# A change to a kernel

A Trainium2 kernel in raw Bass. Each change is traced through the code before it is run; then its result is given, and at the end why.

## The inputs

From the reference program:

~~~python
kernel_name = 'mk_gnn_preln_d2_gnn_r8_45eb65'
~~~

The reference program's inputs, by name, type and shape:

~~~text
x: float32 [12500, 64]
src: int32 [200000]
dst: int32 [200000]
edge_attr_64: float32 [200000, 64]
L0_gnn_W1l: float32 [64, 64]
L0_gnn_W1r: float32 [64, 64]
L0_gnn_b1: float32 [64]
L0_gnn_W2l: float32 [64, 64]
L0_gnn_W2r: float32 [64, 64]
L0_gnn_b2: float32 [64]
L1_gnn_W1: float32 [192, 64]
L1_gnn_b1: float32 [64]
L1_gnn_W2: float32 [64, 64]
L1_gnn_b2: float32 [64]
~~~

## The kernel

This version passes the check below. Parts that the changes do not touch are left out, as marked.

~~~python
from contextlib import ExitStack
import concourse.bass as bass
from concourse import mybir
P = 128
N = 12500
E = 200000
D = 64
D1 = D + 1
BT = 30
BE = BT * P
NB = -(-E // BE)
FULL = E // BE
REST = E - FULL * BE
W = P
W_SHIFT = 7
WINDOWS = N // W + 1
ROWS = WINDOWS * W
# ... lines 18 to 20 left out
SW = 2 * W
SW_SHIFT = 8
SRC_WINDOWS = -(-N // SW)
GU = 7
NG = SRC_WINDOWS // GU
SLOTS = SRC_WINDOWS * P
RING_ROWS = SLOTS + BE
NONE = 16384
STEPS = ((0, 2), (2, 4), (4, 6), (6, 7))
FETCHED = 2
ET = 6
ES = BT // ET
# ... lines 33 to 36 left out
CH = 8
ZC = 1264
PT = 10
PIECES = BT // PT
AT = 9
QUAD = 4
# ... lines 43 to 56 stand in the diff
AX = mybir.AxisListType.X
F32 = mybir.dt.float32
BF16 = mybir.dt.bfloat16
# ... lines 60 to 64 left out
class Own:
    def __init__(self, nc, own, name):
        self.nc, self.own, self.name, self.all = nc, own, name, []
    def tmp(self, s, shape, dt=F32):
        return self.own.enter_context(self.nc.sbuf_tensor(f"{self.name}_{s}", shape, dt))
    def psum(self, s, shape, dt=F32):
        return self.own.enter_context(self.nc.psum_tensor(f"{self.name}_{s}", shape, dt))
# ... lines 72 to 83 left out
def wait_alone(eng, sem, value):
    if not isinstance(value, int):
        value = eng.to_reg(value)
    eng.wait_ge(sem, 1)
    eng.wait_ge(sem, value)
# ... lines 89 to 92 left out
def in_rings(eng, count, ring, body, rounds=1):
# ... lines 94 to 113 left out
        part = slice(i * n, (i + 1) * n)
# ... lines 115 to 121 left out
        part = slice(i * n, (i + 1) * n)
# ... lines 123 to 142 left out
    def __init__(self, k, o):
        self.parts = 7
        self.square = k.own
        self.sum, self.var, self.root, self.rough, self.fix = (o.tmp(t, [P, WINDOWS]) for t in ("sum", "var", "root", "rough", "fix"))
        self.step, self.centred, self.squared, self.var_ready, self.root_ready = o.sems("step", "centred", "squared", "var_ready", "root_ready")
def constants(nc, ctx, k):
    def sb(name, shape, dt=F32):
        return ctx.enter_context(nc.sbuf_tensor(name, shape, dt))
    def dram(name, shape, dt=F32):
        return nc.dram_tensor(name, shape, dt).ap()
    def sem(name):
        return ctx.enter_context(nc.semaphore(name))
    k.got_landed = several(NG, sem, "got_landed")
    k.missed_landed = {name: [sem(f"{name}_{what}_landed") for what in ("got", "other", "attr")] for name in ("missed1", "missed2", "missed3")}
    k.ident = sb("ident", [P, P])
# ... lines 158 to 163 left out
    k.node_of = sb("node_of", [P, 2])
# ... lines 165 to 181 left out
    k.parts = sb("parts", [P, WINDOWS, PARTS, D], BF16)
# ... lines 183 to 185 left out
    k.slot_rows = dram("slot_rows", [NB, SLOTS], BF16)
# ... lines 187 to 212 left out
        half = len(tile_groups)
# ... lines 214 to 218 left out
        blocks_made, blocks_stored, offset_landed, row_landed, zeros_stored, w_turned, step, d_rows_made, d_rows_stored = o.sems(
            "blocks_made", "blocks_stored", "offset_landed", "row_landed", "zeros_stored", "w_turned", "step", "d_rows_made", "d_rows_stored")
# ... lines 221 to 379 left out
    def __init__(self, k, rows, index, edge_attr):
        self.k, self.rows, self.index = k, rows, index
        self.attr = edge_attr[0:FULL * BE, :].rearrange("(p t) d -> p t d", t=ET)
        self.loaded, self.tiles = 0, 0
    def load(self, eng, upto):
        while self.loaded < min(upto, EARLY_LAST):
            if self.loaded >= EARLY_BUFS:
                self.wait_chunk(eng, self.loaded - EARLY_BUFS)
            self.load_to(eng, self.loaded, self.rows[self.loaded % EARLY_BUFS])
            self.loaded += 1
    def load_to(self, eng, c, rows):
        at = (ES * FIRST_EARLY + c) * P
# ... lines 392 to 397 left out
        pool.indirect_dma_start(self.k.early_sorted, bass.IndirectOffsetOnAxis(ap=index, axis=0),
                                rows[:, t, :], None).then_inc(self.k.early_scattered[c % EARLY_BUFS], 16)
    def scatter(self, pool, tiles):
        for at in range(self.tiles, min(self.tiles + tiles, EARLY_LAST * ET)):
            self.send(pool, at // ET, at % ET, self.rows[at // ET % EARLY_BUFS], self.index[:, at:at + 1])
            self.tiles = at + 1
# ... lines 404 to 407 left out
    def __init__(self, nc, own, k):
        o = Own(nc, own, "early")
        self.k = k
        self.pairs = [(e, min(e + 2, EARLY)) for e in range(0, EARLY, 2)]
        self.dst_rows = o.tmp("dst_rows", [2 * SRC_WINDOWS, len(self.pairs), P], BF16)
        self.turn_ps = o.psum("turn_ps", [P, 1024], BF16)
        self.index_made, self.turned, self.kept, self.stored = o.sems("index_made", "turned", "kept", "stored")
        own.callback(o.clear)
# ... lines 416 to 448 left out
        staged, turned, h_t_ready, product, kept = o.sems("staged", "turned", "h_t_ready", "product", "kept")
# ... lines 450 to 593 left out
class Sorting:
    def __init__(self, k, o):
        self.k = k
        self.member, self.planes = o.tmp("member", [P, BT, SRC_COLS], BF16), o.tmp("planes", [P, BT, 2, SRC_COLS], BF16)
        self.number = pair(o.tmp, "number", [P, 3, BT, QUAD], BF16)
        self.earlier, self.tile_rows = o.tmp("earlier", [BT, SRC_WINDOWS], BF16), o.tmp("tile_rows", [BT, BT, P], BF16)
        self.ranks = o.tmp("ranks", [P, BT, SRC_WINDOWS], BF16)
        self.rank, self.rank_quads, self.rank_of = o.tmp("rank", [P, BT]), o.tmp("rank_quads", [P, BT, QUAD], BF16), o.tmp("rank_of", [P, NB, BT], BF16)
        self.missed = o.tmp("missed", [P, 1])
        self.hot = o.tmp("slot_hot", [P, BT, P], BF16)
        self.slot_now = o.tmp("slot_now", [P, SRC_WINDOWS], BF16)
        self.row = o.tmp("slot_row", [SRC_WINDOWS, P], BF16)
        self.count_ps, self.rank_ps, self.slot_ps = o.psum("count_ps", [P, 512]), o.psum("rank_ps", [P, 512]), o.psum("slot_ps", [P, 512])
        self.row_ps = o.psum("row_ps", [P, 1024], BF16)
        self.numbered, self.member_made, self.planes_made, self.counted, self.earlier_kept, self.ranked, self.ranks_kept, self.chosen_made = o.sems(
            "numbered", "member_made", "planes_made", "counted", "earlier_kept", "ranked", "ranks_kept", "chosen_made")
        self.rank_taken, self.rank_kept, self.rank_spread, self.hot_made, self.scattered, self.slots_taken, self.row_turned, self.row_made = o.sems(
            "rank_taken", "rank_kept", "rank_spread", "slot_hot_made", "scattered", "slots_taken", "row_turned", "row_made")
        self.tables_made, self.row_stored, self.missed_summed, self.step = o.sems("tables_made", "row_stored", "missed_summed", "sort_step")
# ... lines 613 to 628 left out
        made = dve.tensor_tensor(self.planes[:, :, i, :].rearrange("p t (n q) -> p t n q", q=QUAD), self.member[:].rearrange("p t (n q) -> p t n q", q=QUAD),
                                 wide(self.number[h][:, 1 + i], 2, shape), ALU.mult)
# ... lines 631 to 653 left out
        to = self.rank_ps[:, 0:PT * SRC_WINDOWS].rearrange("p (t w) -> p t w", w=SRC_WINDOWS)
# ... lines 655 to 685 left out
    def scatter(self, pe, c, n, j):
        if j == 0:
            pe.wait_ge(self.planes_made, c + 1)
            if n >= 1:
                pe.wait_ge(self.slots_taken, c)
        pe.wait_ge(self.hot_made, PIECES * c + j + 1)
        to = self.slot_ps[:, 0:2 * SRC_WINDOWS].rearrange("p (i w) -> p i w", i=2)
        for t in range(j * PT, (j + 1) * PT):
            mm = pe.matmul(to, self.hot[:, t, :], self.planes[:, t, :, 0:SRC_WINDOWS], start=(t == 0), stop=(t == BT - 1))
        if j == PIECES - 1:
            mm.then_inc(self.scattered, 1)
# ... lines 697 to 723 left out
        for i, part in enumerate((slice(0, n), slice(n, NB))):
# ... lines 725 to 729 left out
    def count_missed(self, dve):
        flags = self.planes[:].rearrange("p t i w -> p (t i w)")[:, 0:NB * BT]
        dve.wait_ge(self.scattered, NB)
# ... lines 733 to 738 left out
        pe.wait_ge(self.step, 10)
        pe.matmul(self.rank_ps[0:1, 0:1], self.missed[:], self.k.iota[:, 1:2], start=True, stop=True).then_inc(self.missed_summed, 1)
def conv(nc, k, name, sorting):
# ... lines 742 to 748 stand in the diff
        assert all(len(s) == ns for s in steps) and 2 * bs % banks == 0 and bs % bufs == 0
        s = Sorting(k, o) if sorting else None
        home = (0, 1, 2, 0, 1, 2, 1) if sorting else (0, 1, 2, 3, 0, 1, 2)
        hot_t, hot_d = several(max(home) + 1, o.tmp, "hot_t", [P, 2, most], BF16), several(max(home) + 1, o.tmp, "hot_d", [P, GU, SW], BF16)
        lane = home if sorting else tuple(range(NG))
        since, since_row = ([min(n for n in range(1, NG + 1) if of[g - n] == of[g]) for g in range(NG)] for of in (home, lane))
        slot_row = several(max(lane) + 1, o.tmp, "slot_row", [P, most], BF16)
# ... lines 756 to 762 left out
        got, index = [o.tmp(f"got{g}", [P, n, PARTS * D + 2], BF16) for g, n in enumerate(fetched)], pair(o.tmp, "index", [P, NG, FETCHED], U32)
        got_landed, done = k.got_landed, 0 if sorting else NB
# ... lines 765 to 772 left out
        landed = several(NG, o.sem, "landed")
        begun, hot_t_made, hot_d_made, expanded, copied, reduced, summed, dst_ready, moved, added = o.sems(
            "begun", "hot_t_made", "hot_d_made", "expanded", "copied", "reduced", "summed", "dst_ready", "moved", "added")
# ... lines 776 to 799 left out
        def _(sp):
            def load(b, n):
                if sorting:
                    s.store_row(sp, b)
                    sp.wait_ge(s.row_stored, 16 * (b + 1))
                for g in range(NG):
                    if n >= 1 or g >= since_row[g]:
                        sp.wait_ge(hot_t_made, NG * b + g - since_row[g] + 1)
                    n_cols = (GU - fetched[g]) * P
                    sp.dma_start(slot_row[lane[g]][:, 0:n_cols], k.slot_rows[bass.ds(b, 1), g * GU * P:g * GU * P + n_cols].to_broadcast([P, n_cols])).then_inc(landed[g], 16)
            def clear_early(e):
                to = k.early_sorted[bass.ds(RING_ROWS * e, SLOTS), :].rearrange("(p r) d -> p (r d)", p=P)
# ... lines 812 to 815 left out
            if sorting:
# ... lines 817 to 819 left out
                with sp.Fori(1 + EARLY, NB) as b:
                    load(b, MANY)
                sp.wait_ge(zeros_stored, 16 * EARLY)
            else:
                to = k.sorted.rearrange("(p r) d -> p (r d)", p=P)
                pieces = RB * RING_ROWS * D // P // ZC
                for b in range(1, NB):
# ... lines 827 to 834 stand in the diff
            pool.memset(k.acc[:], 0.0).then_inc(begun, 1)
            if sorting:
                pool.tensor_copy(s.tile_rows[:], wide(k.ident_b[0:BT, 0:BT], 2, [BT, BT, P])).then_inc(s.tables_made, 1)
            pool.memset(zero[:], 0.0).then_inc(zero_made, 1)
            def number_rows(b, h, n):
# ... lines 840 to 845 left out
                pool.tensor_copy(index[h][:], row_no[:]).then_inc(index_made, 1)
            def fetch(b, h, n):
# ... lines 848 to 850 left out
                for g in range(NG):
                    if n >= 1:
                        wait_alone(pool, reduced, NG * (b - 1) + g + 1)
                    for f in range(fetched[g]):
                        at = FETCHED - fetched[g] + f
                        pool.indirect_dma_start(got[g][:, f, 0:PARTS * D], None, k.parts_table, bass.IndirectOffsetOnAxis(ap=index[h][:, g, at:at + 1], axis=0)).then_inc(got_landed[g], 16)
# ... lines 857 to 860 left out
            if sorting:
                with pool.Fori(1, NB // 2) as i:
                    for h in range(2):
                        fetch(2 * i + h, h, MANY)
# ... lines 865 to 871 stand in the diff
            def expand(b, h, n, i):
                g, (u0, u1) = i // ns, steps[i // ns][i % ns]
                if i % ns == 0:
                    pe.wait_ge(hot_t_made, NG * b + g + 1)
                if n >= 1 or i >= 2:
                    pe.wait_ge(copied, bs * b + i - 1)
                for u in range(u0, u1):
                    at = (u - u0) * PARTS * D
                    for v in range(2):
                        mm = pe.matmul(rows_ps[(bs * h + i) % banks][:, at:at + PARTS * D], hot_t[home[g]][:, v, u * P:(u + 1) * P],
                                       k.parts[:, 2 * (GU * g + u) + v].rearrange("p i d -> p (i d)"), start=(v == 0), stop=(v == 1))
                mm.then_inc(expanded, 1)
            def reduce(b, h, n, i):
                g, (u0, u1) = i // ns, steps[i // ns][i % ns]
                if i % ns == 0:
                    pe.wait_ge(hot_d_made, NG * b + g + 1)
                if i == 0 and n >= 2:
                    pe.wait_ge(summed, b - 1)
                here = [(u, rows[i % bufs][:, u - u0, 0:wide_cols]) for u in range(u0, u1)]
                if i % ns == ns - 1 and fetched[g]:
                    pe.wait_ge(got_landed[g], 16 * fetched[g] * (done + b + 1))
                    here += [(GU - fetched[g] + f, got[g][:, f, 0:wide_cols]) for f in range(fetched[g])]
                for u, row in here:
                    for v in range(2):
                        mm = pe.matmul(sums[h][:, v * wide_cols:(v + 1) * wide_cols], hot_d[home[g]][:, u, v * P:(v + 1) * P], row,
                                       start=(i == 0 and u == 0 and v == 0), stop=(i == bs - 1 and u == GU - 1), skip_group_check=True)
                if i % ns == ns - 1:
                    mm.then_inc(reduced, 1)
            def move(b, n):
                pe.wait_ge(summed, b + 1)
                if n >= 1:
                    pe.wait_ge(added, b)
                to = [moved_ps[:, v * cols:(v + 2) * cols] for v in range(2)]
                of = block_sum[:, :, 0:cols]
                pe.matmul(to[0].rearrange("p (v d) -> p v d", v=2), moved_to[:, 0:P], of, start=True, stop=False, skip_group_check=True)
                pe.matmul(to[1].rearrange("p (v d) -> p v d", v=2), moved_to[:, P:SW], of, start=False, stop=True, skip_group_check=True).then_inc(moved, 1)
# ... lines 908 to 1000 left out
        def _(dve):
# ... lines 1002 to 1079 left out
            in_turn(dve, first, second)
            take(NB - 1, (NB - 1) % 2, MANY)
            add(NB - 1, MANY)
# ... lines 1083 to 1092 stand in the diff
        self.q = j if isinstance(b, int) and b == 0 else ES * b + j - (ES - 1)
        self.times = b if j else b + 1
class Slot:
    def __init__(self, part, next_part, group, turned, number=None):
        self.part, self.next_part, self.turned, self.number = part, next_part, turned, number
        self.ahead, self.now, self.one_back, self.two_back, self.before = (group(d) for d in (1, 0, -1, -2, -NG))
def wait_positive(eng, sem, value):
    if not isinstance(value, int) or value > 0:
        eng.wait_ge(sem, value)
def sum_edges(nc, k, edge_attr):
    with ExitStack() as own:
# ... lines 1104 to 1107 left out
        home, home_of_part = (0, 1, 2, 0, 1, 2, 1), (0, 1, 0, 1, 0)
        since = [min(n for n in range(1, NG + 1) if home[g - n] == home[g]) for g in range(NG)]
        since_part = [min(n for n in range(1, ES + 1) if home_of_part[j - n] == home_of_part[j]) for j in range(ES)]
        b_win, index = several(ES, o.tmp, "b_win", [P, PARTS * D], BF16), several(RB, o.tmp, "index", [P, BT], U32)
        edges, slot_row = several(NG, o.tmp, "edges", [P, GU, D]), several(NG, o.tmp, "slot_row", [P, GU * P], BF16)
        hot_t, hot = several(max(home) + 1, o.tmp, "hot_t", [P, 2, GU * P], BF16), several(max(home) + 1, o.tmp, "hot", [P, GU, SW], BF16)
        parts = several(max(home) + 1, o.tmp, "parts", [P, GU, PARTS, D1], BF16)
        src_of = pair(o.tmp, "src_of", [P, SRC_WINDOWS, QUAD], BF16)
        distance, minus_node, one = o.tmp("distance", [P, GU * P], BF16), o.tmp("minus_node", [P, 1]), o.tmp("one", [P, 1])
# ... lines 1117 to 1120 left out
        attr_ps, rows_ps, nodes_ps = o.psum("attr_ps", [P, QUAD, P]), o.psum("rows_ps", [P, CH, D]), o.psum("nodes_ps", [P, 512])
        nodes = nodes_ps[:, 0:SW // 2]
        a_ps, sums = several(max(home) + 1, o.psum, "a_ps", [P, CH, D]), pair(o.psum, "sums", [P, 512])
        attr_landed, dst_landed, b_landed, scattered = (several(ES, o.sem, s) for s in ("attr_landed", "dst_landed", "b_landed", "scattered"))
        edges_landed, row_landed, early_dst_landed = (several(n, o.sem, s) for n, s in ((NG, "edges_landed"), (NG, "row_landed"), (EARLY_ROWS, "early_dst_landed")))
        turned, attr_ready, hot_b_made, product, rows_ready, index_made = o.sems("turned", "attr_ready", "hot_b_made", "product", "rows_ready", "index_made")
        split, a_first, a_second, src_ready, rest_landed, nodes_kept = o.sems("split", "a_first", "a_second", "src_ready", "rest_landed", "nodes_kept")
        hot_t_made, expanded, totaled, first_made, left_made, second_made, third_made, summed, added = o.sems(
            "hot_t_made", "expanded", "totaled", "first_made", "left_made", "second_made", "third_made", "summed", "added")
        scalars_made, distant, other_made = o.sems("scalars_made", "distant", "other_made")
        early_turned, early_ready, early_used, early_hot_made, early_hot_used, early_b_landed = o.sems(
            "early_turned", "early_ready", "early_used", "early_hot_made", "early_hot_used", "early_b_landed")
# ... lines 1133 to 1174 stand in the diff
            return NB - 1 if isinstance(group.index, int) and group.index == 0 else group.index - 1
        @block.sync
        def _(sp):
            last = edge_attr[FULL * BE:FULL * BE + REST_P * ET, :].rearrange("(p t) d -> p (t d)", t=ET)
            rest = edge_attr[FULL * BE + REST_P * ET:E, :].rearrange("(p t) d -> p (t d)", p=1)
            most = REST_P // 16 * 16
            def load(part):
                b, j = part.b, part.j
                again = not isinstance(b, int) or b >= 2 or b == 1 and j == 0
                at = NB - 1 if isinstance(b, int) and b == 0 else b - 1
                before = Part(b - 1, j, None)
                if again:
                    sp.wait_ge(turned, before.q + 1)
                if isinstance(b, int) and b == 0:
                    sp.dma_start(attr[j][REST_P:REST_P + 1, 0:REST_T * D], rest).then_inc(rest_landed, 16)
                    sp.dma_start(attr[j][most:REST_P, :], last[most:REST_P, :]).then_inc(rest_landed, 16)
                    sp.wait_ge(rest_landed, 32)
                    sp.dma_start(attr[j][0:most, :], last[0:most, :]).then_inc(attr_landed[j], 16)
                else:
                    sp.dma_start(attr[j][:], edge_attr[0:FULL * BE, :].rearrange("(p t) d -> p (t d)", t=ET)[bass.ds((ES * at + j) * P, P), :]).then_inc(attr_landed[j], 16)
                if again:
                    sp.wait_ge(product, before.q + 1)
                least = sp.value_load(k.block_row[0:1, bass.ds(ES * at + (NB + j), 1)], min_val=0, max_val=N)
                sp.dma_start(b_win[j][:], k.b_table[bass.ds(least, P), :]).then_inc(b_landed[j], 16)
                if again:
                    sp.wait_ge(hot_b_made, before.q + 1)
                sp.dma_start(dst_row[j][:], k.dst_rows[bass.ds(at, 1), j * ET * P:(j + 1) * ET * P].to_broadcast([P, ET * P])).then_inc(dst_landed[j], 16)
# ... lines 1202 to 1222 stand in the diff
                if group.early:
# ... lines 1224 to 1235 stand in the diff
            def slot(s):
                if s.number == 1 - NG:
                    for j in range(1, ES):
                        k.early.load_to(sp, EARLY * ES - ES + j, rows[j])
                if s.part is not None:
                    load(s.part)
                if s.now is not None:
                    take(s.now, s.before)
            in_turn(sp, slot)
        @block.gpsimd
        def _(pool):
            def slot(s):
                if s.number == 1 - NG:
                    pool.wait_ge(late_made, 1)
                    for j in range(1, ES):
                        for t in range(ET):
                            k.early.send(pool, EARLY * ES - ES + j, t, rows[j], late_index[:, (j - 1) * ET + t:(j - 1) * ET + t + 1])
                if s.part is None:
                    return
                b, j = s.part.b, s.part.j
# ... lines 1256 to 1263 stand in the diff
                    at = j * ET + t
                    pool.indirect_dma_start(k.sorted, bass.IndirectOffsetOnAxis(ap=index[s.part.ring][0:used, at:at + 1], axis=0), rows[j][0:used, t, :], None).then_inc(scattered[j], 16)
            in_turn(pool, slot)
            k.early.wait_all(pool, EARLY * ES)
            for s in range(ES):
                pool.wait_ge(scattered[s], 16 * ET * Part(NORMAL - 1, s, None).times)
        @block.tensor
        def _(pe):
            pe.sem_inc(expanded, NG)
            pe.sem_inc(summed, 2 * NG)
            def turn(part, now):
                pe.wait_ge(attr_landed[part.j], 16 * part.times)
# ... lines 1276 to 1278 left out
                for i in range(ET // 2):
                    mm = pe.transpose(attr_ps[:, i, :], attr[part.j][:, i * P:(i + 1) * P], k.ident[:])
                mm.then_inc(turned, 1)
            def products(part):
                q, j = part.q, part.j
                to = home_of_part[j]
                pe.wait_ge(attr_ready, q + 1)
                wait_positive(pe, rows_ready, q)
                for i in range(ET // 2):
                    pe.matmul(rows_ps[:, 2 * i:2 * i + 2, :], attr_t[to][:, i, :], k.edge_attr_w[:], start=(i == 0), stop=False, skip_group_check=True)
                pe.wait_ge(hot_b_made, q + 1)
                pe.wait_ge(b_landed[j], 16 * part.times)
                for t in range(ET):
                    for i in range(PARTS):
                        mm = pe.matmul(rows_ps[:, t, :], hot_b[to][:, t * P:(t + 1) * P], b_win[j][:, i * D:(i + 1) * D],
# ... lines 1294 to 1311 stand in the diff
                        units, half = (slice(2 * i, 2 * i + 2), slice(0, 2)) if i < QUAD - 1 else (slice(GU - 1, GU), slice(1, 2))
                        mm = pe.matmul(a_ps[at][:, units, :], early_t[:, i, :], k.edge_attr_w[:, half, :], start=(i == 0), stop=False, skip_group_check=True)
                    mm.then_inc(early_used, 1)
                    if g == 0:
                        pe.wait_ge(early_b_landed, 16 * (group.index + 1))
                    pe.wait_ge(early_hot_made, group.done)
                    for u in range(GU):
                        for v in range(2):
                            for i in range(PARTS):
                                mm = pe.matmul(a_ps[at][:, u, :], early_hot[:, v, u * P:(u + 1) * P], early_b[:, v, i * D:(i + 1) * D], start=False, stop=False, skip_group_check=True)
                    mm.then_inc(early_hot_used, 1)
                for u in range(GU):
                    for v in range(2):
                        for i in range(PARTS):
                            first = v == 0 and i == 0 and not group.early
                            mm = pe.matmul(a_ps[at][:, u, :], hot_t[at][:, v, u * P:(u + 1) * P], k.parts[:, 2 * (GU * g + u) + v, i, :],
# ... lines 1328 to 1343 stand in the diff
                if s.number == -NG:
                    turn(s.part, None)
                if s.next_part is not None:
                    turn(s.next_part, s.now)
                if s.part is not None:
                    products(s.part)
                if s.two_back is not None:
                    sum_up(s.two_back)
                if s.ahead is not None and s.ahead.early:
                    early_turn(s.ahead, s.turned)
                if s.now is not None:
                    expand(s.now)
# ... lines 1356 to 1359 left out
        def _(act):
            def turned_back(part):
                act.wait_ge(turned, part.q + 1)
                wait_positive(act, product, part.q + 1 - since_part[part.j])
                act.copy(attr_t[home_of_part[part.j]][:], attr_ps[:, 0:ET // 2, :]).then_inc(attr_ready, 1)
            def rest(part):
                b, j = part.b, part.j
                act.wait_ge(product, part.q + 1)
                if isinstance(b, int) and b == 1 and j:
                    k.early.wait_chunk(act, EARLY * ES - ES + j)
# ... lines 1370 to 1397 stand in the diff
                wait_positive(act, early_used, group.done - 1)
                act.copy(early_t[:], attr_ps[:]).then_inc(early_ready, 1)
            def split_first(i):
                part = slice(i * GW, (i + 1) * GW)
                act.copy(k.parts[:, part, 0, :], own_a[:, part, :]).then_inc(a_first, 1)
            def split_second(i):
                part = slice(i * GW, (i + 1) * GW)
                act.wait_ge(split, 2 * i + 1)
                act.copy(k.parts[:, part, 1, :], left[i % 2][:]).then_inc(a_second, 1)
            def slot(s):
# ... lines 1408 to 1436 left out
            final = group_at(NG * NB - 1)
# ... lines 1438 to 1440 left out
        def _(dve):
            dve.tensor_scalar(minus_node[:], k.node_of[:, 1:2], -1.0, None, ALU.mult).then_inc(scalars_made, 1)
            dve.memset(one[:], 1.0).then_inc(scalars_made, 1)
            dve.tensor_scalar(late_index[:], k.place[:, FIRST_EARLY + EARLY - 1, ET:BT], float((EARLY - 1) * RING_ROWS), None, ALU.add).then_inc(late_made, 1)
# ... lines 1445 to 1447 left out
            dve.sem_inc(hot_t_made, NG)
            dve.sem_inc(third_made, NG + 1)
            dve.sem_inc(added, 2)
            def make_hot_b(part):
                j = part.j
                dve.wait_ge(dst_landed[j], 16 * part.times)
                wait_positive(dve, product, part.q + 1 - since_part[j])
                dve.tensor_scalar(hot_b[home_of_part[j]][:], dst_row[j][:], k.node_of[:, 0:1], None, ALU.is_equal).then_inc(hot_b_made, 1)
# ... lines 1456 to 1464 stand in the diff
                dve.wait_ge(a_first, i + 1)
                dve.tensor_tensor(left[i % 2][:], own_a[:, part, :], k.parts[:, part, 0, :], ALU.subtract).then_inc(split, 1)
# ... lines 1467 to 1476 stand in the diff
                dve.wait_ge(early_dst_landed[r], 16 * (len(range(r, NG, EARLY_ROWS)) * group.index + g // EARLY_ROWS + 1))
                wait_positive(dve, early_hot_used, group.done - 1)
                for v in range(2):
# ... lines 1480 to 1501 stand in the diff
                g = group.g
# ... lines 1503 to 1509 stand in the diff
                    make_index(s.part)
                if s.number == -NG:
# ... lines 1512 to 1515 left out
                    make_hot_b(s.next_part)
                if s.one_back is not None:
# ... lines 1518 to 1524 stand in the diff
                if s.ahead is not None and s.now is not None and s.ahead.early:
                    make_early_hot(s.ahead)
# ... lines 1527 to 1530 left out
                if s.number == -1:
                    dve.wait_ge(split, 2 * GROUPS)
                    link(dve, dve.memset(acc[:], 0.0), added, 3)
                    make_hot_t(s.ahead)
                    make_early_hot(s.ahead)
            in_turn(dve, slot)
            final = group_at(NG * NB - 1)
# ... lines 1538 to 1545 stand in the diff
        half, per_bank = SRC_WINDOWS, GU
        src_i, dst_i, key = (o.tmp(s, [P, BT], I32) for s in ("src_i", "dst_i", "key"))
        row_no, other_no, attr_no = (o.tmp(s, [P, BT], U32) for s in ("row_no", "other_no", "attr_no"))
        real, missed, key_window, key_node = (o.tmp(s, [P, BT]) for s in ("real", "missed", "key_window", "key_node"))
        edge_no, block_start = o.tmp("edge_no", [P, BT]), o.tmp("block_start", [P, NB])
        got, other, attr = o.tmp("got", [P, PARTS, D], BF16), o.tmp("other", [P, PARTS, D], BF16), o.tmp("attr", [P, P])
# ... lines 1552 to 1554 left out
        attr_ps = o.psum("attr_ps", [P, 512])
        table_stored, tables_made, ids_landed, ids_taken, index_made = o.sems("table_stored", "tables_made", "ids_landed", "ids_taken", "index_made")
        got_landed, other_landed, attr_landed = k.missed_landed[name]
        rows_taken = o.sem("rows_taken")
        turned, attr_ready, attr_product, spread_made, product, cleared, added, counted, step = o.sems(
# ... lines 1560 to 1693 left out
def program(nc, io, out):
    k = Core()
    shape = [P, GW, D]
    with ExitStack() as ctx:
# ... lines 1698 to 1715 left out
        with ExitStack() as own:
            k.own = own.enter_context(nc.sbuf_tensor("own_part", [P, WINDOWS, D], F32))
            k.numbers = own.enter_context(nc.sbuf_tensor("numbers", [P, NB, 3, BT], BF16))
            k.src_window, k.src_no, k.dst_no = (k.numbers[:, :, i, :] for i in range(3))
            with nc.sbuf_tensor("centred", [P, WINDOWS, D], F32) as k.centred:
# ... lines 1721 to 1724 left out
            rows = [own.enter_context(nc.sbuf_tensor(f"early_rows{i}", [P, ET, D], F32)) for i in range(EARLY_BUFS)]
# ... lines 1726 to 1730 left out
            with nc.sbuf_tensor("centred2", [P, WINDOWS, D], F32) as k.centred:
# ... lines 1732 to 1755 left out
~~~

## The check

Each version is built for the chip and then run in the instruction-level simulator with its race detector on. The run must end, and the outputs must be finite and agree with the reference within bounds. A version can fail by a data race, a semaphore race, a deadlock, NaN or inf, wrong values, a read of memory that it has not written, or a refusal by the build. The simulator fills memory that was never written with NaN and refuses most reads of bytes that still belong to an earlier tile.

## Change 1, to the kernel above

~~~diff
--- before.py
+++ after.py
@@ -43,14 +43,15 @@
 SRC_COLS = -(-SRC_WINDOWS // QUAD) * QUAD
 PARTS = 3
 EPS = 1e-5
-EARLY, ROUND, ROUNDS, AHEAD, STARTED, EARLY_AT = 7, 7, 6, 3, 4, 2
+EARLY, ROUND, ROUNDS, STARTED = 10, 5, 8, 3
+LONG = (ROUND + 1) * NG
 NORMAL, FIRST_EARLY, RB = NB - EARLY, FULL - EARLY, ROUND
-EARLY_BUFS, BETWEEN, AFTER = 4, 5, 3
+EARLY_BUFS, BETWEEN, AFTER, EACH = 4, 5, 3, 4
 ZE = 112
 EARLY_LAST = EARLY * ES - (ES - 1)
 EARLY_ROWS = 3
 assert GROUPS * GW == WINDOWS and NG * GU == SRC_WINDOWS and PIECES * PT == BT and NB == FULL + 1 and NB % 2 == 1 and REST <= SUB
-assert AHEAD + (ROUND + 1) * ROUNDS + 2 == NB and STARTED + ROUND * ROUNDS == NORMAL and EARLY == ROUNDS + 1 and AHEAD == EARLY_AT + 1
+assert 1 + (ROUND + 1) * ROUNDS + 4 == NB and STARTED + ROUND * ROUNDS == NORMAL and EARLY == ROUNDS + 2
 assert 1 << W_SHIFT == W and 1 << SW_SHIFT == SW and SRC_WINDOWS * SW == ROWS
 ALU = mybir.AluOpType
 ACT = mybir.ActivationFunctionType
@@ -742,7 +743,7 @@
     with ExitStack() as own:
         o = Own(nc, own, name)
         cols = D1 if sorting else D
-        fetched = [1 + g % 2 for g in range(NG)]
+        fetched = [1 + g % 2 if sorting else 1 for g in range(NG)]
         steps = [[(u, min(u + 2, GU - n)) for u in range(0, GU - n, 2)] for n in fetched]
         ns = len(steps[0])
         bs, cut, banks, bufs, most = NG * ns, 8, 2 if sorting else 3, 3, (GU - min(fetched)) * P
@@ -827,8 +828,8 @@
                     load(b, MANY)
                     if b <= pieces:
                         sp.dma_start(to[:, (b - 1) * ZC:b * ZC], zero[:]).then_inc(zeros_stored, 16)
-                    if b % 3 == 0:
-                        k.early.load(sp, BETWEEN + EARLY_BUFS + (b // 3 - 2))
+                    if b >= 3:
+                        k.early.load(sp, BETWEEN + 2 + EACH * b // ET)
                 sp.wait_ge(zeros_stored, 16 * pieces)
         @block.gpsimd
         def _(pool):
@@ -865,7 +866,7 @@
             else:
                 for b in range(2, NB - 1):
                     fetch(b, b % 2, MANY)
-                    k.early.scatter(pool, 2)
+                    k.early.scatter(pool, EACH)
             fetch(NB - 1, (NB - 1) % 2, MANY)
         @block.tensor
         def _(pe):
@@ -1083,10 +1084,11 @@
             if sorting:
                 s.count_missed(dve)
 class Group:
-    def __init__(self, item, g, early, index, parity, ring):
-        self.item, self.g, self.early, self.index, self.parity, self.ring = item, g, early, index, parity, ring
-        self.number = NG * item + g
-        self.done = NG * index + g + 1
+    def __init__(self, number, turn, r, g, early, index, done, item, tally, ring, opens, closes):
+        self.number, self.turn, self.r, self.g = number, turn, r, g
+        self.early, self.index, self.done, self.ring = early, index, done, ring
+        self.item, self.tally, self.opens, self.closes = item, tally, opens, closes
+        self.parity = 1 if closes else 0
 class Part:
     def __init__(self, b, j, ring, read=None):
         self.b, self.j, self.ring, self.read = b, j, ring, read
@@ -1133,42 +1135,44 @@
         block = own.enter_context(nc.Block())
         own_a = acc[:].rearrange("p w d -> p (w d)")[:, 0:WINDOWS * D].rearrange("p (w d) -> p w d", d=D)
         def group_at(at):
-            item, g = at // NG, at % NG
-            if item < 0 or item >= NB:
+            if at < 0 or at >= NG * NB:
                 return None
-            if item < AHEAD:
-                index = max(item - 1, 0)
-                return Group(item, g, item == 0, index, item % 2, index)
-            return round_group((item - AHEAD) // (ROUND + 1), (item - AHEAD) % (ROUND + 1) * NG + g)
+            if at < NG:
+                return Group(at, 1, at, at, True, 0, at + 1, 0, at, None, True, True)
+            return round_group(0, at - NG)
         def round_group(i, s):
-            w, g = s // NG, s % NG
-            item, parity = AHEAD + (ROUND + 1) * i + w, (AHEAD + w) % 2
-            if w == EARLY_AT:
-                return Group(item, g, True, i + 1, parity, None)
-            n = AHEAD - 1 + w - (1 if w > EARLY_AT else 0)
-            return Group(item, g, False, ROUND * i + n, parity, n % RB)
+            d, s = s // LONG, s % LONG
+            pair_no, at = s // (2 * NG), s % (2 * NG)
+            g, side = at // 2, at % 2
+            early = pair_no == 1 and side == 0
+            n = (side, 2, 3 + side)[pair_no]
+            before = (at + 1, 2 * NG + g + 1, 3 * NG + at + 1)[pair_no]
+            index = i + (d + 1) if early else ROUND * i + (ROUND * d + n)
+            done = NG * i + (NG * (d + 1) + g + 1) if early else ROUND * NG * i + (ROUND * NG * d + before)
+            return Group(LONG * i + (LONG * d + s + NG), LONG // NG * i + (LONG // NG * d + s // NG + 2), s % NG, g, early, index, done,
+                         6 * i + (6 * d + 2 * pair_no + side + 1), 3 * NG * i + (3 * NG * d + NG * (pair_no + 1) + g), n, side == 0, side == 1)
         def round_part(i, p):
-            n, j = p // ES, p % ES
-            w = n - (AHEAD - 1)
-            read = AHEAD + (ROUND + 1) * i + w + (1 if w >= EARLY_AT else 0)
-            return Part(ROUND * i + (n + STARTED), j, (n + STARTED) % RB, read)
+            m, j = p // ES, p % ES
+            return Part(ROUND * i + (STARTED + m), j, (STARTED + m) % RB, 6 * i + (1, 1, 3, 3, 5)[m])
         def in_turn(eng, slot):
             taken = {-NG: (0, 0)}
             taken.update({1 - NG + j: (1, j) for j in range(ES)})
-            taken.update({2 * (ES * m + j) + 1: (2 + m, j) for m in range(2) for j in range(ES)})
-            def at_start(at):
-                return Part(*taken[at], taken[at][0]) if at in taken else None
+            taken.update({1 + j: (2, j) for j in range(ES)})
+            starts = {1 + p * LONG // (ROUND * ES): p for p in range(ROUND * ES)}
+            def part_at(at):
+                if at in taken:
+                    return Part(*taken[at], taken[at][0])
+                return round_part(0, starts[at - NG]) if at - NG in starts else None
             def of_round(i, s):
                 return round_part(i, starts[s]) if s in starts else None
-            for at in range(-NG, AHEAD * NG):
-                slot(Slot(at_start(at), at_start(at + 1), lambda d: group_at(at + d), at_start(max(t for t in taken if t <= at + 1)), at))
-            long = NG * (ROUND + 1)
-            starts = {1 + p * long // (ROUND * ES): p for p in range(ROUND * ES)}
-            with eng.Fori(0, ROUNDS) as i:
-                for s in range(long):
+            for at in range(-NG, NG + LONG):
+                turned = max(t for t in range(-NG, at + 2) if part_at(t) is not None)
+                slot(Slot(part_at(at), part_at(at + 1), lambda d: group_at(at + d), part_at(turned), at))
+            with eng.Fori(1, ROUNDS) as i:
+                for s in range(LONG):
                     slot(Slot(of_round(i, s), of_round(i, s + 1), lambda d: round_group(i, s + d), of_round(i, max(t for t in starts if t <= s + 1))))
-            for at in range(NG * (AHEAD + (ROUND + 1) * ROUNDS), NG * NB):
-                slot(Slot(None, None, lambda d: group_at(at + d), None, at))
+            for at in range(NG + LONG * ROUNDS, NG * NB):
+                slot(Slot(None, None, lambda d: group_at(at + d), round_part(ROUNDS - 1, ROUND * ES - 1), at))
         def block_of(group):
             if group.early:
                 return group.index + FIRST_EARLY
@@ -1202,21 +1206,21 @@
             def early_row(e, g):
                 sp.dma_start(early_dst[g % EARLY_ROWS][:], k.early_dst[bass.ds(e, 1), g * GU * P:(g + 1) * GU * P].to_broadcast([P, GU * P])).then_inc(early_dst_landed[g % EARLY_ROWS], 16)
             def take(group, before):
-                g, item = group.g, group.item
+                g, r = group.g, group.r
                 if g == 0 and not group.early:
                     both = [16 * ET * (group.index + 1), 16 * ET * group.index]
                     if not isinstance(group.index, int):
                         both = [sp.to_reg(v) for v in both]
                     for s in range(ES):
                         wait_positive(sp, scattered[s], both[min(s, 1)])
-                if g == 0 and group.early and not isinstance(item, int):
+                if g == 0 and group.early and not (isinstance(group.index, int) and group.index == 0):
                     for j in range(1, ES):
                         k.early.wait_chunk(sp, EARLY * ES - ES + j)
-                    sp.wait_ge(expanded, NG * (item - 3) + 2 * NG)
+                    sp.wait_ge(expanded, group.number + 1 - 2 * NG + NG)
                 sp.wait_ge(hot_t_made, group.number + 1)
                 sp.wait_ge(other_made, group.number + 1)
-                sp.dma_start(slot_row[g][:], k.slot_rows[bass.ds(block_of(group), 1), g * GU * P:(g + 1) * GU * P].to_broadcast([P, GU * P])).then_inc(row_landed[g], 16)
-                if before is None and g >= NG - 2:
+                sp.dma_start(slot_row[r][:], k.slot_rows[bass.ds(block_of(group), 1), g * GU * P:(g + 1) * GU * P].to_broadcast([P, GU * P])).then_inc(row_landed[r], 16)
+                if before is None and r >= NG - 2:
                     sp.wait_ge(split, 2 * GROUPS)
                 if before is not None:
                     sp.wait_ge(early_turned if before.early else totaled, before.done)
@@ -1224,12 +1228,12 @@
                     of = k.early_sorted[bass.ds(RING_ROWS * group.index, SLOTS), :]
                 else:
                     of = k.sorted[group.ring * RING_ROWS:group.ring * RING_ROWS + SLOTS, :]
-                sp.dma_start(edges[g][:], of.rearrange("(i w) d -> i w d", w=SRC_WINDOWS)[:, g * GU:(g + 1) * GU, :]).then_inc(edges_landed[g], 16)
+                sp.dma_start(edges[r][:], of.rearrange("(i w) d -> i w d", w=SRC_WINDOWS)[:, g * GU:(g + 1) * GU, :]).then_inc(edges_landed[r], 16)
                 if group.early and g < EARLY_ROWS:
                     early_row(group.index, g)
-                if before is not None and before.early and g + EARLY_ROWS < NG:
+                if before is not None and before.early and before.g + EARLY_ROWS < NG:
                     sp.wait_ge(early_hot_made, before.done)
-                    early_row(before.index, g + EARLY_ROWS)
+                    early_row(before.index, before.g + EARLY_ROWS)
                 if group.early and g == 0:
                     least = sp.value_load(k.block_row[0:1, bass.ds(group.index + ((1 + ES) * NB + FIRST_EARLY), 1)], min_val=0, max_val=N)
                     sp.dma_start(early_b[:], k.b_table[bass.ds(least, SW), :].rearrange("(v p) d -> p v d", v=2)).then_inc(early_b_landed, 16)
@@ -1256,8 +1260,8 @@
                 if j == 0:
                     wait_alone(pool, index_made, b + 1)
                     if s.part.read is not None:
-                        for g in range(NG):
-                            pool.wait_ge(edges_landed[g], 16 * (s.part.read + 1))
+                        for landed in edges_landed:
+                            pool.wait_ge(landed, 16 * s.part.read)
                 wait_alone(pool, rows_ready, s.part.q + 1)
                 used = REST_P + 1 if isinstance(b, int) and b == 0 else P
                 for t in range(ET):
@@ -1294,18 +1298,18 @@
                                        start=False, stop=(t == ET - 1 and i == PARTS - 1), skip_group_check=True)
                 mm.then_inc(product, 1)
             def early_turn(group, part):
-                pe.wait_ge(edges_landed[group.g], 16 * (group.item + 1))
+                pe.wait_ge(edges_landed[group.r], 16 * group.turn)
                 pe.wait_ge(attr_ready, part.q + 1)
                 wait_positive(pe, early_ready, group.done - 1)
                 for i in range(QUAD):
                     u = min(2 * i, GU - 2)
-                    mm = pe.transpose(attr_ps[:, i, :], edges[group.g][:, u:u + 2, :].rearrange("p u d -> p (u d)"), k.ident[:])
+                    mm = pe.transpose(attr_ps[:, i, :], edges[group.r][:, u:u + 2, :].rearrange("p u d -> p (u d)"), k.ident[:])
                 mm.then_inc(early_turned, 1)
             def expand(group):
-                g, at = group.g, home[group.g]
+                g, at = group.g, home[group.r]
                 pe.wait_ge(hot_t_made, group.number + 1 + NG)
                 pe.wait_ge(other_made, group.number + 1 + NG)
-                pe.wait_ge(third_made, group.number + 1 - since[g] + NG + 1)
+                pe.wait_ge(third_made, group.number + 1 - since[group.r] + NG + 1)
                 if group.early:
                     pe.wait_ge(early_ready, group.done)
                     for i in range(QUAD):
@@ -1328,16 +1332,17 @@
                                            start=first, stop=(v == 1 and i == PARTS - 1), skip_group_check=group.early)
                 mm.then_inc(expanded, 1)
             def sum_up(group):
-                at = home[group.g]
+                at = home[group.r]
                 pe.wait_ge(third_made, group.number + 1 + NG + 1)
                 for w in range(2 * GU):
                     u, v, half = w // 2, w % 2, w // GU
-                    if w % GU == 0:
-                        pe.wait_ge(added, 2 * group.number + half + 2)
+                    if w % GU == 0 and group.opens:
+                        pe.wait_ge(added, 2 * group.tally + half + 2)
                     to = sums[half][:, (w % GU) * D1:(w % GU + 1) * D1]
                     for i in range(PARTS):
                         n = D1 if i == 0 else D
-                        mm = pe.matmul(to[:, 0:n], hot[at][:, u, v * P:(v + 1) * P], parts[at][:, u, i, 0:n], start=(i == 0), stop=(i == PARTS - 1), skip_group_check=True)
+                        mm = pe.matmul(to[:, 0:n], hot[at][:, u, v * P:(v + 1) * P], parts[at][:, u, i, 0:n], start=(group.opens and w % GU == 0 and i == 0),
+                                       stop=(group.closes and w % GU == GU - 1 and i == PARTS - 1), skip_group_check=True)
                     if w % GU == GU - 1:
                         mm.then_inc(summed, 1)
             def slot(s):
@@ -1370,28 +1375,28 @@
                 wait_positive(act, scattered[j], 16 * ET * (part.times - 1))
                 act.copy(rows[j][:], rows_ps[:, 0:ET, :]).then_inc(rows_ready, 1)
             def take_src(group):
-                wait_alone(act, third_made, group.number + 1)
+                wait_alone(act, third_made, group.number + NG)
                 act.copy(src_of[group.parity][:], wide(k.slot_src[:, bass.ds(block_of(group), 1), :].rearrange("p b w -> p (b w)"), 2, [P, SRC_WINDOWS, QUAD])).then_inc(src_ready, 1)
             def first_part(group):
-                g, at = group.g, home[group.g]
+                g, at = group.g, home[group.r]
                 if group.early:
                     act.wait_ge(expanded, group.number + 1 + NG)
                 else:
                     act.wait_ge(totaled, group.done)
-                act.wait_ge(summed, 2 * (group.number + 1 - since[g] + NG))
+                act.wait_ge(summed, 2 * (group.number + 1 - since[group.r] + NG))
                 act.activation(parts[at][:, :, 0, 0:D], a_ps[at][:, 0:GU, :], ACT.Relu).then_inc(first_made, 1)
             def second_part(group):
-                at = home[group.g]
+                at = home[group.r]
                 act.wait_ge(left_made, group.number + 1)
                 act.copy(parts[at][:, :, 1, 0:D], a_ps[at][:, 0:GU, :]).then_inc(second_made, 1)
             def distances(group):
-                act.wait_ge(row_landed[group.g], 16 * (group.item + 1))
+                act.wait_ge(row_landed[group.r], 16 * group.turn)
                 act.wait_ge(other_made, group.number + NG)
-                act.activation(distance[:], slot_row[group.g][:], ACT.Square, bias=minus_node[:]).then_inc(distant, 1)
+                act.activation(distance[:], slot_row[group.r][:], ACT.Square, bias=minus_node[:]).then_inc(distant, 1)
             def other_half(group):
-                g, at = group.g, home[group.g]
+                g, at = group.g, home[group.r]
                 act.wait_ge(distant, group.number + 1)
-                act.wait_ge(expanded, group.number + 1 - since[g] + NG)
+                act.wait_ge(expanded, group.number + 1 - since[group.r] + NG)
                 act.activation(hot_t[at][:, 1, :], distance[:], ACT.Relu, bias=one[:], scale=-1.0).then_inc(other_made, 1)
             def early_back(group):
                 act.wait_ge(early_turned, group.done)
@@ -1456,9 +1461,9 @@
             def make_index(part):
                 b = part.b
                 at = NB - 1 if isinstance(b, int) and b == 0 else b - 1
-                if not isinstance(b, int):
+                if not isinstance(b, int) or b >= STARTED:
                     for s in range(ES):
-                        dve.wait_ge(scattered[s], 16 * ET * Part(b - 3, s, None).times)
+                        dve.wait_ge(scattered[s], 16 * ET * Part(b - 2, s, None).times)
                 dve.tensor_scalar(index[part.ring][:], k.place[:, bass.ds(at, 1), :].rearrange("p b t -> p (b t)"), float(part.ring * RING_ROWS), None, ALU.add).then_inc(index_made, 1)
             def split_rest(i):
                 part = slice(i * GW, (i + 1) * GW)
@@ -1467,10 +1472,10 @@
                 dve.wait_ge(a_second, i + 1)
                 dve.tensor_tensor(k.parts[:, part, 2, :], left[i % 2][:], k.parts[:, part, 1, :], ALU.subtract).then_inc(split, 1)
             def make_hot_t(group):
-                g, at = group.g, home[group.g]
-                dve.wait_ge(row_landed[g], 16 * (group.item + 1))
-                dve.wait_ge(expanded, group.number + 1 - since[g] + NG)
-                dve.tensor_scalar(hot_t[at][:, 0, :], slot_row[g][:], k.node_of[:, 0:1], None, ALU.is_equal).then_inc(hot_t_made, 1)
+                g, at = group.g, home[group.r]
+                dve.wait_ge(row_landed[group.r], 16 * group.turn)
+                dve.wait_ge(expanded, group.number + 1 - since[group.r] + NG)
+                dve.tensor_scalar(hot_t[at][:, 0, :], slot_row[group.r][:], k.node_of[:, 0:1], None, ALU.is_equal).then_inc(hot_t_made, 1)
             def make_early_hot(group):
                 g = group.g
                 r = g % EARLY_ROWS
@@ -1480,22 +1485,22 @@
                     made = dve.tensor_scalar(early_hot[:, v, :], early_dst[r][:], k.node_of[:, v:v + 1], None, ALU.is_equal)
                 made.then_inc(early_hot_made, 1)
             def add_edges(group):
-                g, at = group.g, home[group.g]
-                dve.wait_ge(edges_landed[g], 16 * (group.item + 1))
+                g, at = group.g, home[group.r]
+                dve.wait_ge(edges_landed[group.r], 16 * group.turn)
                 dve.wait_ge(expanded, group.number + 1 + NG)
-                dve.tensor_tensor(a_ps[at][:, 0:GU, :], a_ps[at][:, 0:GU, :], edges[g][:], ALU.add).then_inc(totaled, 1)
+                dve.tensor_tensor(a_ps[at][:, 0:GU, :], a_ps[at][:, 0:GU, :], edges[group.r][:], ALU.add).then_inc(totaled, 1)
             def rest_of_first(group):
-                at = home[group.g]
+                at = home[group.r]
                 dve.wait_ge(first_made, group.number + 1)
                 dve.scalar_tensor_tensor(a_ps[at][:, 0:GU, :], a_ps[at][:, 0:GU, :], 0.0, parts[at][:, :, 0, 0:D], ALU.max, ALU.subtract).then_inc(left_made, 1)
             def make_hot(group):
-                g, at = group.g, home[group.g]
+                g, at = group.g, home[group.r]
                 if g == 0:
                     dve.wait_ge(src_ready, group.item + 1)
-                dve.wait_ge(summed, 2 * (group.number + 1 - since[g] + NG))
+                dve.wait_ge(summed, 2 * (group.number + 1 - since[group.r] + NG))
                 same_number(dve, hot[at], nodes.bitcast(BF16), src_of[group.parity], g)
             def third_part(group):
-                at = home[group.g]
+                at = home[group.r]
                 dve.wait_ge(second_made, group.number + 1)
                 dve.tensor_tensor(parts[at][:, :, 2, 0:D], a_ps[at][:, 0:GU, :], parts[at][:, :, 1, 0:D], ALU.subtract).then_inc(third_made, 1)
             def add_sums(group):
@@ -1503,7 +1508,7 @@
                 for half in range(2):
                     part = acc[:, (2 * g + half) * GU:(2 * g + half + 1) * GU, :]
                     dve.wait_ge(summed, 2 * (group.number + NG) + half + 1)
-                    dve.wait_ge(added, 2 * group.number + half + 2)
+                    dve.wait_ge(added, 2 * group.tally + half + 2)
                     dve.tensor_tensor(part, part, sums[half][:, 0:GU * D1].rearrange("p (w d) -> p w d", d=D1), ALU.add).then_inc(added, 1)
             def slot(s):
                 if s.part is not None and s.part.j == 0:
@@ -1518,7 +1523,7 @@
                     rest_of_first(s.one_back)
                     make_hot(s.one_back)
                     third_part(s.one_back)
-                if s.two_back is not None:
+                if s.two_back is not None and s.two_back.closes:
                     add_sums(s.two_back)
                 if s.now is not None and not s.now.early:
                     add_edges(s.now)
@@ -1538,8 +1543,7 @@
             rest_of_first(final)
             make_hot(final)
             third_part(final)
-            for at in (NG * NB - 2, NG * NB - 1):
-                add_sums(group_at(at))
+            add_sums(final)
 def add_missed(nc, k, name, io, table, cols, edges):
     with ExitStack() as own:
         o = Own(nc, own, name)
~~~

### Trace

1. Hunks in order.
   - Constants: `EARLY` 7→10, `ROUND` 7→5, `ROUNDS` 8, `STARTED` 3, new `LONG` and `EACH`. They touch `k.sorted`, `k.early_sorted` and the `RB` index tiles.
   - `conv`: `fetched` depends on `sorting`. It touches `got`, `steps`, `bs`, `most` and the waits on `got_landed`.
   - `conv` sync: early loads run at every `b >= 3`.
   - `conv` gpsimd: `scatter(pool, EACH)`.
   - `Group`: fields `turn`, `r`, `tally`, `opens`, `closes`.
   - `sum_edges`: `group_at`, `round_group`, `round_part`, `in_turn`; paired blocks share one PSUM accumulation in `sums`.
   - `take`, the pool slot, `early_turn`, `expand`, `sum_up`, the ACT and DVE helpers: tiles indexed by `r`, landed counts by `turn`, `added` by `tally`.

2. Constants. BE = 3840, FULL = 52, NB = 53 and REST = 320. The asserts give 1 + 6·8 + 4 = 53, NORMAL = 43 = 3 + 5·8, and EARLY = 10 = 8 + 2. RING_ROWS = 49·128 + 3840 = 10112. `pieces` = 5·10112·64/128/1264 = 20, an exact division, and blocks 1 to 20 zero the ring before `sp.wait_ge(zeros_stored, 16 * pieces)`. `pairs` has five entries, so five 128-column pieces fit the 1024-column `turn_ps`. These close.

3. Shapes in the second `conv`. With `fetched` all 1, each `steps[g]` is (0,2), (2,4), (4,6), so ns = 3 and bs = 21. Before, the odd groups had (0,2), (2,4), (4,5), also three steps. `most` stays 768. In `fetch`, `at = FETCHED - fetched[g] + f` is 1, and `here` adds unit `GU - 1 + 0` = 6 from `got[g][:, 0]`. Units 0 to 6 are covered once each. Shapes close.

4. The semaphore for those fetches. Does its count agree with the new `fetched` across both convs? The semaphores come from `constants`: `k.got_landed = several(NG, sem, "got_landed")`, entered on the outer context and not on `o`. In `conv`, `got_landed, done = k.got_landed, 0 if sorting else NB`. The `done` term is NB for the second conv, so the first conv's increments are still in the semaphore. The increment is `.then_inc(got_landed[g], 16)`, once per `f` in `range(fetched[g])`. The wait is `pe.wait_ge(got_landed[g], 16 * fetched[g] * (done + b + 1))`.

   For even g the first conv leaves 16·1·53 = 848. The second conv waits for 16·(53 + 0 + 1) = 864 at b = 0, which needs exactly its own first fetch. That is sound.

   For odd g, `1 + g % 2 if sorting else 1` is 2 in the first conv, leaving 32·53 = 1696. In the second conv:
   - b = 0: wait 16·54 = 864, already met.
   - b = 26: wait 16·80 = 1280, already met.
   - b = 52: wait 16·106 = 1696, met before any fetch of this conv.

   Before the change the same waits were 32·54 = 1728 up to 32·106 = 3392, each above the leftover. Now none of the 53 waits of g = 1, 3, 5 holds the tensor queue.

5. Does another edge order the fetch before the matmul? The reader is `pe.matmul(sums[h]..., hot_d[home[g]][:, u, ...], row, ...)` with `row` from `got[g][:, f, 0:wide_cols]`. The other waits printed in `reduce` are `hot_d_made` and `summed`, and `expand` waits on `hot_t_made` and `copied`; none is incremented by this DMA. The even groups' `got_landed` waits do not help: the last one before the read of `got[1]` is g = 0's, and it counts only g = 0's fetches. g = 1 is fetched after g = 0, so even issue order gives nothing. The opposite edge is kept by `wait_alone(pool, reduced, NG * (b - 1) + g + 1)`, which orders a fetch after the earlier read, not before the next read. The DVE lines 1002 to 1079 are left out; nothing printed gives a substitute order. The DMA write of `got[1]` and the matmul read of it are therefore unordered.

6. What could the read see? At b = 0 an early read could meet what `got[1]` held before the fetch; later it could meet the previous block's rows. Landing earlier by luck would leave values correct, but the unordered pair remains for the race detector.

7. Early loads. At b, `7 + 4*b//6` chunks are asked for; chunk 6 + 4b//6 needs chunk 2 + 4b//6 scattered, at most 18 + 4b tiles. If the pool starts from the 30 tiles of `BETWEEN` (that part is left out), it has 26 + 4b' after block b', so b' = b − 2 suffices, and that does not depend on sync's later work. At b = 5, chunk 9 needs chunk 5, complete at pool block 3. No cycle appears.

8. Schedule in `sum_edges`. The first groups are numbers 0 to 6, early. Then s = 0, 1, 2 give g 0, 0, 1 with sides 0, 1, 0, numbers 7, 8, 9, turn 2, r 0, 1, 2. `turn` rises once every seven groups, matching one DMA per `r`. At s = 14 the early group has index 1 and done 8; the normal one beside it has index 2 and done 15, after fourteen normal groups. The tail at 343 has d = 8, early index 9 and last normal index 42 = NORMAL − 1. Counts close.

9. Shared `sums`. `start` is set only at an opening group's first window of each half, and the skill's PSUM page says this clears the bank's bits and not its data. Windows 1 to 6 then overwrite on their first matmul, and the closing group adds. The opener waits `added` at 2·tally + 2 + half; number 7 has tally 7. The closer number 8 has tally 7 too, and `add_sums` runs only for closers, so `added` rises by two per tally. The final group closes, so one `add_sums(final)` suffices. This closes.

10. Forecast. The paired accumulation and new schedule hold on the printed lines. The fault comes earlier, in the second conv: odd groups wait for 864 to 1696 on semaphores already at 1696, so the matmul reads `got[1]`, `got[3]` and `got[5]` with no order against their fetches. The unordered access exists on every schedule; whether the values are wrong depends on timing. A data race is expected first.

Verdict before the run: it fails with a data race (chance of passing: 4 in 100).

### Result

The version failed with a data race.

~~~text
RaceCondition: Single-core race (core 0)
READ(conv2_got1) without proper synchronization with prior op WRITE(conv2_got1) that updates got_landed1 to 1712, but this READ only waited on got_landed1 >= 1696. The prior op is SDMA packets on SWDGE queue 0 (qPoolDynamic) engines 0,1,2,3,4,5,6,7,8,9,10,11,12,13,14,15 (#561 on engine 0).
Prior Instruction I-8234 :  PL DMACopy out=[dt.bfloat16@conv2_got1_set:[[194, 128], [1, 192]]] in=[dt.bfloat16@parts_table_set:[[192, 12544], [1, 192]], dt.uint32@conv2_index0_set+3:[[14, 128], [1, 1]], R[Pool_last_index_8232]] queue=qPoolDynamic mode=Copy oob_is_err=True cce_op=AluOpType.bypass single_packet=False ant_dge_precooked=False  update:S[got_landed1]+=16
Current Instruction I-10881 :  PE Matmult out=[dt.float32@conv2_sums0_set:[[512, 128], [1, 192]]] in=[dt.bfloat16@conv2_got1_set:[[194, 128], [1, 192]], dt.bfloat16@conv2_hot_d1_set+1536:[[1792, 128], [1, 128]]] start_tensor_calc=False stop_tensor_calc=False tile_size=(128, 128) tile_position=(0, 0) 
~~~

## Trying a fix

Step 4 found this fault: `got_landed1` stands at 1696 after the first conv, so the fetch raising it to 1712, conv2's first into `conv2_got1`, is never awaited. The wait in `reduce` needs the leftover counted with the first conv's fetches, `1 + g % 2`, and this conv's with `fetched[g]`.

~~~diff
--- before.py
+++ after.py
@@ -891,5 +891,5 @@
                 here = [(u, rows[i % bufs][:, u - u0, 0:wide_cols]) for u in range(u0, u1)]
                 if i % ns == ns - 1 and fetched[g]:
-                    pe.wait_ge(got_landed[g], 16 * fetched[g] * (done + b + 1))
+                    pe.wait_ge(got_landed[g], 16 * fetched[g] * (b + 1) + 16 * (1 + g % 2) * done)
                     here += [(GU - fetched[g] + f, got[g][:, f, 0:wide_cols]) for f in range(fetched[g])]
                 for u, row in here:
~~~

With `done` 0 the first conv waits as before. In the second, odd groups wait for 1712 at b = 0 and 2544 at b = 52, exactly the increments made by then; even groups keep 864 to 1696. No tile or extra wait is added and no count exceeds the supply. The remaining risk is a fault in the early loads or in `sum_edges` that the first stop hid; the printed counts there close. Chance of passing: 80 in 100.

The patched version passed the check.

The run confirms that the split count orders the odd groups' fetches and that nothing behind it fails the check; the patched version was not run on a chip. The patch cures the fault and gives up no part of the change. Even groups keep their old counts. The scheduling and early-load hunks passed only together with the rest, so none is proven alone.

## Why change 1 failed

The rule comes from the code: a count carried over from an earlier phase must be computed with that phase's increments per block, not with the current phase's. The old product `fetched[g] * (done + b + 1)` was right only while both convs used the same `fetched`; that equality protected these lines before the change.

The fault could also show on a chip: the Trainium skill's DMA page says that only the full increment shows that data has landed, and the odd groups' waits count no increment of this conv's fetches, so the matmul may read stale rows.

The trace in hindsight. The forecast was right. Step 4 decided it by setting the leftover against the first and last waits. The first run bears out step 5, which had found no printed edge between the fetch and the matmul, with some DVE lines left out. Step 7 rested on a guess of 30 starting tiles in a left-out part. Steps 8 and 9 were not reached by the first failure; the patched version passed with their schedule and tallies in place, which is consistent with them but tests neither alone. No second fault showed.

To carry over. When a change alters the increments per trip of one user of a semaphore that an earlier phase shares, compute the leftover with the earlier phase's count and compare it with the new phase's first and last waits.
